# A change to a kernel

A Trainium2 kernel in raw Bass. Each change is traced through the code before it is run; then its result is given, and at the end why.

## The inputs

From the reference program:

~~~python
kernel_name = 'mk_flamingo_gated_d1_seqx_r4_fe80a8'
~~~

The reference program's inputs, by name, type and shape:

~~~text
x: float32 [32, 112, 256]
ctx_1024: float32 [32, 375, 256]
mask_BxS2_bk0: bool [32, 375]
g_xattn: float32 [1]
g_ffn: float32 [1]
L0_xattn_kv_gate: float32 []
L0_xattn_gamma_media: float32 [256]
L0_xattn_beta_media: float32 [256]
L0_xattn_gamma_lat: float32 [256]
L0_xattn_beta_lat: float32 [256]
L0_xattn_Wq: float32 [256, 512]
L0_xattn_Wk: float32 [256, 512]
L0_xattn_Wv: float32 [256, 512]
L0_xattn_Wout: float32 [512, 256]
L0_ffn_conf_w: float32 [8, 256]
L0_ffn_conf_b: float32 [8]
L0_ffn_gate_w: float32 [8, 1024, 256]
L0_ffn_up_w: float32 [8, 1024, 256]
L0_ffn_down_w: float32 [8, 256, 1024]
L0_ffn_wealth: float32 [8]
~~~

## The kernel

This version passes the check below. Parts that the changes do not touch are left out, as marked.

~~~python
from contextlib import ExitStack
import concourse.bass as bass
from concourse import mybir
F32 = mybir.dt.float32
F32R = mybir.dt.float32r
F16 = mybir.dt.float16
I32 = mybir.dt.int32
U8 = mybir.dt.uint8
ALU = mybir.AluOpType
ACT = mybir.ActivationFunctionType
AX = mybir.AxisListType
P = 128
B, S, D = 32, 112, 256
SC = 375
CJ, CP = 3, 125
KD = D // P
H, DH = 8, 64
INNER = H * DH
MB = INNER // P
NK = SC + S + 1
QC = NK
TC = NK + S
KC = 4
KR = NK // KC
E, I = 8, 1024
# ... lines 26 to 29 left out
PQ, PZ, PK, PV_, NPIECE = 0, 2, 4, 4 + MB, 4 + MB + KC
PRO = 2 + NPIECE
QB = MB // 2
SLOT_PIECES = {0: [PQ, PQ + 1], 2: [PK, PK + 1], 3: [PK + 2], 4: [PK + 3, PV_], 5: [PV_ + 1], 6: [PV_ + 2], 7: [PV_ + 3]}
SLOTS = 3
LN_MAX = D ** 0.5
V_TOP = 2.0 ** 13
# ... lines 37 to 43 stand in the diff
WCOL = 3 * KD * I
WG, WU, WD = 0, KD * I, 2 * KD * I
WPB = B // E
WCH = WCOL // WPB
WLD, WAHEAD = 8, 2
# ... lines 49 to 51 left out
def build(nc, x, ctxt, mask, scal, lnw, wqkv, wout, confw, confbw, wffn, out):
    xs = nc.dram_tensor("routed_rows", (XROWS, XW), F32).ap()
    wsp = nc.dram_tensor("split_experts", (E, P, 2, WCOL), F32).ap()
    ctx = ExitStack()
    with ctx:
# ... lines 57 to 63 left out
        scal_sb = sb("scal_sb", [P, 3], F32)
        gates = sb("gates", [P, 2], F32)
# ... lines 66 to 68 left out
        before = sb("before", [1, E, E], F32)
# ... lines 70 to 75 left out
        pad_row_i = sb("pad_row_i", [1, E], I32)
# ... lines 77 to 94 left out
        padrows = sb("padrows", [P, XW], F32)
# ... lines 96 to 105 left out
        wr = sb("wr", [P, 4, KD * INNER], F32, pa)
        wparts = sb("wparts", [P, 2, WCH], F32R, pa)
        ws = sb("ws", [P, 2, 4, KD * INNER], F32R, pa)
        lnv = sb("lnv", [P, 4, KD], F32, pa)
        lnkv = sb("lnkv", [P, 2, KD], F32, pa)
        confT = sb("confT", [P, KD, E], F32, pa)
        confb = sb("confb", [S, 2, E], F32, pa)
        ones = sb("ones", [P, P], F32, pa)
        absln = sb("absln", [P, 4, KD], F32, pa)
        reach = sb("reach", [P, 2, KD], F32, pa)
        vmax = sb("vmax", [P, 1], F32, pa)
        vscale = sb("vscale", [P, 1], F32, pa)
# ... lines 118 to 164 left out
        absw = wparts[:, 0, 0:KD * INNER].bitcast(F32)
        pp = ExitStack()
        simP = [psum(f"simP{i}", [P, 512], pp) for i in range(2)]
        ptP = [psum(f"ptP{i}", [P, KC, P], pp) for i in range(2)]
        oP = psum("oP", [P, INNER], pp)
        fP = [psum(f"fP{i}", [P, 512], pp) for i in range(2)]
# ... lines 171 to 196 left out
        s_wld, s_cld, s_const, s_ident, s_pad0 = sem("s_wld"), sem("s_cld"), sem("s_const"), sem("s_ident"), sem("s_pad0")
        s_abs, s_reach, s_vsum, s_vch = sem("s_abs"), sem("s_reach"), sem("s_vsum"), sem("s_vch")
        s_wsplit, s_wready, s_gate, s_dconst = sem("s_wsplit"), sem("s_wready"), sem("s_gate"), sem("s_dconst")
# ... lines 200 to 207 left out
        s_pthi, s_ptlo, s_pv = sem("s_pthi"), sem("s_ptlo"), sem("s_pv")
# ... lines 209 to 215 left out
        s_order, s_padr, s_tab, s_tabch, s_padw = [sem(n) for n in ("s_order", "s_padr", "s_tab", "s_tabch", "s_padw")]
        s_wld2 = [sem(f"s_wld2_{i}") for i in range(WAHEAD)]
        s_xt = [sem(f"s_xt{i}") for i in range(4)]
# ... lines 219 to 227 left out
        def holds(b, lo, hi):
            return lo <= b <= hi if isinstance(b, int) else True
        def seq(b, n):
            if isinstance(b, int) and b > B - 3 and n >= PK:
                n -= KD
            return b * NPIECE + (PRO + n)
        def zseq(b, k):
            return k if isinstance(b, int) and b == 0 else seq(b - 2, PZ + k)
        block = ctx.enter_context(nc.Block())
        @block.sync
        def _(sp):
            def load_rows(b, p):
                need(sp, s_z, b - 1)
                apart(sp)
                bb = bass.ds(b, 1)
                sp.dma_start(xc[p][:, :, :], ctxt[bb, :, :].rearrange("a (p j) d -> (a p) j d", j=CJ)).then_inc(s_xc[p], 16)
                sp.dma_start(xl[p][:, :], x[bb, :, :].rearrange("a s d -> (a s) d")).then_inc(s_xc[p], 16)
            def load_mask(b, p):
                need(sp, s_madd, b - 1)
                apart(sp)
                sp.dma_start(mraw[p][:, :], mask[bass.ds(b, 1), :].to_broadcast([S, SC])).then_inc(s_mask[p], 16)
            def load_residual(b, p):
                need(sp, s_x1, b - 1)
                apart(sp)
                sp.dma_start(xres[p][:, :], x[bass.ds(b, 1), :, :].rearrange("a s d -> (a s) d")).then_inc(s_xres[p], 16)
            def store_x1(b, p):
                sp.wait_ge(s_x1, b + 1)
# ... lines 255 to 261 stand in the diff
            def put_weights(e, q):
                sp.wait_ge(s_wlo, e * WPB + q + 1)
                apart(sp)
                sp.dma_start(wsp[bass.ds(e, 1), :, :, q * WCH:(q + 1) * WCH].rearrange("a p h c -> (a p) h c"),
                             wparts[:, :, :].bitcast(F32)).then_inc(s_wput, 16)
            def turn_of(b, g, k):
# ... lines 268 to 274 left out
                late = not isinstance(b, int) or b < B + 2
# ... lines 276 to 285 left out
            with sp.Fori(2, E) as g:
# ... lines 287 to 290 left out
            def load_expert(n):
                e = sp.value_load(order_i[0:1, n:n + 1], min_val=0, max_val=E - 1)
                step_ = WCOL // WLD
                for c in range(WLD):
# ... lines 295 to 310 stand in the diff
            for n in range(SLOTS, E):
                last = sp.value_load(tile_end_i[0:1, n - SLOTS:n - SLOTS + 1], min_val=0, max_val=NT)
                sp.wait_ge(s_down, last + 1)
                apart(sp)
                load_expert(n)
            for c in range(WAHEAD):
                sp.wait_ge(s_wld2[c], 16 * WLD // WAHEAD * E)
        @block.gpsimd
        def _(pool):
            nc.gpsimd.memset(ident[:, :], 0.0).then_inc(s_ident, 1)
            nc.gpsimd.memset(ones[:, :], 1.0).then_inc(s_ident, 1)
# ... lines 322 to 330 left out
            nc.gpsimd.memset(padrows[:, :], 0.0).then_inc(s_ident, 1)
# ... lines 332 to 337 left out
            nc.gpsimd.affine_select(out=earlier[:, :], in_=ones[0:S, 0:S], compare_op=ALU.is_gt, fill=0.0,
                                    base=0, pattern=[[1, S]], channel_multiplier=-1).then_inc(s_const, 1)
            pool.wait_ge(s_dconst, 1)
            pool.dma_start(xs[E * CAP:E * CAP + P, :], padrows[:, :]).then_inc(s_pad0, 16)
            pool.dma_start(out[TOK:TOK + P, :], padrows[:, 0:D]).then_inc(s_pad0, 16)
            def rstd(b):
                chain = [0]
                def link(ins):
                    chain[0] += 1
                    ins.then_inc(s_rch, 1)
# ... lines 348 to 358 left out
                nc.gpsimd.tensor_tensor(lat, lat, rs_t[:, 2:3], ALU.mult).then_inc(s_rstd, 1)
            def rows_lo(b, p):
                pool.wait_ge(s_zhi, b + 1)
                apart(pool)
                nc.gpsimd.tensor_tensor(zTs[p][:, 1, :, :], zT[:, :, :], zTs[p][:, 0, :, :].bitcast(F32), ALU.subtract).then_inc(s_zsplit, 1)
            def mask_bias(b, p):
# ... lines 365 to 367 left out
                nc.gpsimd.tensor_scalar(madd[p][:, 0:SC].rearrange("q (j r) -> q j r", j=CJ),
                                        mraw[p][:, :].rearrange("q (r j) -> q j r", j=CJ),
                                        NEG, None, ALU.mult).then_inc(s_madd, 1)
            def rstd1(b):
                pool.wait_ge(s_mv1, b + 1)
                apart(pool)
                nc.gpsimd.tensor_scalar(rs1[:, 0:1], mv1[:, 1:2], EPS, None, ALU.add).then_inc(s_rch1, 1)
# ... lines 375 to 377 left out
            def split_weights(b):
                pool.wait_ge(s_wst, 16 * (b + 1) if isinstance(b, int) else b * 16 + 16)
# ... lines 380 to 384 left out
                nc.gpsimd.tensor_tensor(wparts[:, 1, :], wstage, wparts[:, 0, :].bitcast(F32), ALU.subtract).then_inc(s_wlo, 1)
            def copy_rows(b, p, pair):
                pool.wait_ge(s_z2, b + 1)
                need(pool, s_scat, pair * 64)
                apart(pool)
                nc.gpsimd.tensor_copy(zrow[:, p, 0, 0:D], z2[p][:, :])
                nc.gpsimd.tensor_copy(zrow[:, p, 1, 0:D], z2[p][:, :]).then_inc(s_zcopy, 1)
# ... lines 392 to 397 stand in the diff
                        pool.indirect_dma_start(xs[:, :], bass.IndirectOffsetOnAxis(ap=slot_i[:, c, p:p + 1], axis=0),
                                                zrow[:, p, c, :], None).then_inc(s_scat, 16)
            def load_count(b, p, step):
                return (b // 2 + 1) * step if isinstance(b, int) else (b - p) * (step // 2) + step
            def body(b, p, j=None):
                tail_pair = (b - 1) // 2 if isinstance(b, int) else (j - 1 if p == 0 else j)
                if isinstance(b, int) and B - 2 <= b < B:
# ... lines 405 to 415 left out
                if p == 1 and holds(b, 3, B + 1):
                    scatter((b - 3) // 2 if isinstance(b, int) else j - 1)
# ... lines 418 to 427 left out
            with pool.Fori(1, PAIRS - 2) as j:
# ... lines 429 to 432 left out
            def load_tile(t, k):
                row = pool.value_load(t_row_i[0:1, t:t + 1] if isinstance(t, int) else t_row_i[0:1, bass.ds(t, 1)],
                                      min_val=0, max_val=E * CAP)
                pool.dma_start(xt[k][:, :], xs[bass.ds(row, P), :]).then_inc(s_xt[k], 16)
            def add_tile(t, k):
                pool.wait_ge(s_yw, t + 1)
                apart(pool)
                pool.indirect_dma_start(out[:, :], bass.IndirectOffsetOnAxis(ap=xt[k][:, D:D + 1].bitcast(I32), axis=0),
                                        ysb[k % 2][:, :], None, compute_op=ALU.add).then_inc(s_add, 16)
            def step(t, k):
                if holds(t, 2, NT):
                    pool.wait_ge(s_add, t * 16 - 16)
                    apart(pool)
                if holds(t, 0, NT - 3):
                    load_tile(t + 2, (k + 2) % 4)
                if holds(t, 1, NT):
# ... lines 449 to 455 stand in the diff
            pool.wait_ge(s_x1st[0], 16 * PAIRS)
            pool.wait_ge(s_x1st[1], 16 * PAIRS)
            for t in range(3):
                step(t, t % 4)
            with pool.Fori(0, 14) as j:
                for k in range(4):
                    step(j * 4 + (3 + k), (3 + k) % 4)
            for t in range(59, NT + 1):
                step(t, t % 4)
            pool.wait_ge(s_add, 16 * NT)
        @block.scalar
        def _(act):
            for i in range(3):
                act.dma_start(wr[:, i, :], wqkv[i, :, :]).then_inc(s_wld, 16)
            act.dma_start(wr[:, 3, :], wout[:, :]).then_inc(s_wld, 16)
            act.dma_start(scal_sb[:, :], scal[0:1, :].to_broadcast([P, 3])).then_inc(s_cld, 16)
            act.dma_start(lnv[:, :, :], lnw[:, :, :]).then_inc(s_cld, 16)
            act.dma_start(confT[:, :, :], confw[:, :, :]).then_inc(s_cld, 16)
            act.dma_start(confb[:, :, :].rearrange("p a e -> p (a e)"), confbw[0:1, :].to_broadcast([S, 2 * E])).then_inc(s_cld, 16)
            act.wait_ge(s_cld, 64)
            nc.scalar.activation(gates[:, :], scal_sb[:, 0:2], ACT.Tanh).then_inc(s_gate, 1)
            act.wait_ge(s_reach, 1)
            nc.scalar.activation(absln[:, 0:2, :], lnv[:, 0:2, :], ACT.Abs)
            nc.scalar.activation(absln[:, 2:4, :], lnkv[:, :, :], ACT.Abs)
            act.wait_ge(s_wld, 64)
            nc.scalar.activation(absw, wr[:, 2, :], ACT.Abs).then_inc(s_abs, 1)
            def rows_out(b):
                need(act, s_zsplit, b)
                for k in range(KD):
                    act.wait_ge(s_piece, zseq(b, k) + 1)
                    nc.scalar.activation(zT[:, k, 0:SC], fP[k][:, 0:SC], ACT.Identity,
                                         bias=lnv[:, 1, k:k + 1], scale=lnv[:, 0, k:k + 1]).then_inc(s_phi, 1)
            def rows_hi(b, p):
                act.wait_ge(s_plo, zseq(b, KD - 1) + 1)
# ... lines 490 to 500 left out
            def exps(b, p, h):
                n = b * H + h
# ... lines 503 to 506 left out
            def probs_hi(b, h):
                n = b * H + h
                act.wait_ge(s_pt, n + 1)
                need(act, s_pv, n - 1)
                nc.scalar.activation(pT[h % 2][:, 0, :, 0:S], ptP[h % 2][0:KR, :, 0:S], ACT.Copy, scale=P_TOP).then_inc(s_pthi, 1)
# ... lines 512 to 514 left out
            def norm2_out(b):
                act.wait_ge(s_z2t, b + 1)
                nc.scalar.activation(z2T[:, :, :], z2T_P, ACT.Copy).then_inc(s_z2c, 1)
            def route_exps(pair):
                act.wait_ge(s_lg, pair * 2 + 2)
                nc.scalar.activation(ex[:, :, :], lg[:, :, :], ACT.Exp, scale=-1.0).then_inc(s_rexp, 1)
            def route_gap(pair):
                act.wait_ge(s_oh, pair + 1)
                nc.scalar.activation(gexp[:, :], gap[:, :], ACT.Exp).then_inc(s_gexp, 1)
            def body(b, p, pair=None):
# ... lines 525 to 532 stand in the diff
                        if h == 2:
                            rows_hi(b + 2, p)
                    if holds(b, 0, B - 2):
                        for n in SLOT_PIECES.get(h, []):
                            piece_hi(b + 1, 1 - p, n)
                    if h < 2 and holds(b, 1, B):
                        probs_hi(b - 1, H - 2 + h)
                    if h >= 2 and holds(b, 0, B - 1):
# ... lines 541 to 546 stand in the diff
                            route_exps(pair_)
                        if h == 5:
                            route_gap(pair_)
            rows_out(0)
# ... lines 551 to 559 left out
            with act.Fori(1, PAIRS - 2) as j:
# ... lines 561 to 579 left out
            def step(t, k):
                q = k % 2
                if holds(t, 0, NT - 1):
                    silu(t, 0)
                if holds(t, 1, NT):
                    act_hi(t - 1, 1 - q, 1)
                if holds(t, 0, NT - 2):
                    tile_hi(t + 1, 1 - q)
                if holds(t, 0, NT - 1):
                    silu(t, 1)
                if holds(t, 0, NT - 1):
# ... lines 591 to 600 stand in the diff
            for t in range(3):
                step(t, t % 4)
            with act.Fori(0, 14) as j:
                for k in range(4):
                    step(j * 4 + (3 + k), (3 + k) % 4)
            for t in range(59, NT + 1):
                step(t, t % 4)
        @block.vector
        def _(dve):
# ... lines 610 to 612 left out
            nc.vector.tensor_scalar(reg_off[:, :], iot[0:1, 0:E], float(CAP), None, ALU.mult)
            nc.vector.tensor_copy(tok_id[:, 0:1], iot[0:S, 0:1])
            nc.vector.tensor_scalar(tok_id[:, 1:2], iot[0:S, 0:1], float(S), None, ALU.add)
            nc.vector.tensor_scalar(padrows[:, D:D + 1].bitcast(I32), iot[:, 0:1], float(TOK), None, ALU.add).then_inc(s_dconst, 1)
            for e in range(E):
                nc.vector.memset(regoff_b[:, e:e + 1], float(e * CAP))
# ... lines 619 to 661 stand in the diff
                dve.wait_ge(s_xc[p], load_count(b, p, 32))
                for i in range(CJ):
                    nc.vector.bn_stats(bn[0:CP, i, :], xc[p][:, i, :])
                nc.vector.bn_stats(bn[0:S, 3, :], xl[p][:, :]).then_inc(s_bn, 1)
# ... lines 666 to 671 left out
            def norm_rows(b, p):
                dve.wait_ge(s_rstd, b + 1)
                need(dve, s_piece, 0 if isinstance(b, int) and b == 0 else zseq(b - 1, KD - 1) + 1)
                for i in range(CJ):
                    nc.vector.tensor_scalar(z[0:CP, i, :], xc[p][:, i, :], mv[0:CP, i, 0:1], rs[0:CP, i:i + 1], ALU.subtract, ALU.mult)
                nc.vector.tensor_scalar(z[0:S, 3, :], xl[p][:, :], mv[0:S, 3, 0:1], rs[0:S, 3:4], ALU.subtract, ALU.mult).then_inc(s_z, 1)
            def latents_out(b):
                need(dve, s_zsplit, b)
                for k in range(KD):
                    dve.wait_ge(s_phi, zseq(b, k) + 1)
                    src = fP[k][:, SC:SC + S]
                    nc.vector.tensor_scalar(zT[:, k, SC:SC + S], src, lnkv[:, 0, k:k + 1], lnkv[:, 1, k:k + 1], ALU.mult, ALU.add)
                    nc.vector.tensor_scalar(zT[:, k, QC:QC + S], src, lnv[:, 2, k:k + 1], lnv[:, 3, k:k + 1], ALU.mult, ALU.add).then_inc(s_plo, 1)
            def piece_lo(b, p, n):
# ... lines 686 to 694 left out
                nc.vector.tensor_tensor(o, i, hi, ALU.subtract).then_inc(s_plo, 1)
            def masked_max(b, p, h):
# ... lines 697 to 702 left out
                nc.vector.tensor_tensor_reduce(out=ms[h % 2][:, :], in0=simP[h % 2][0:S, 0:NK], in1=madd[p][:, :], scale=-SCALE,
                                               scalar=3.0e38, op0=ALU.add, op1=ALU.min, accum_out=nmax[p][:, h:h + 1]).then_inc(s_max, 1)
            def probs_lo(b, h):
                n = b * H + h
                dve.wait_ge(s_pthi, n + 1)
                nc.vector.scalar_tensor_tensor(out=pT[h % 2][:, 1, :, 0:S], in0=ptP[h % 2][0:KR, :, 0:S], scalar=P_TOP,
                                               in1=pT[h % 2][:, 0, :, 0:S], op0=ALU.mult, op1=ALU.subtract).then_inc(s_ptlo, 1)
            def heads_out(b, p):
                dve.wait_ge(s_pv, b * H + H)
                nc.vector.reciprocal(rinv[:, :], rsum[p][:, :]).then_inc(s_rinv, 1)
                dve.wait_ge(s_rinv, b + 1)
                need(dve, s_aot, b)
                nc.vector.tensor_tensor(ao[:, :].rearrange("p (h d) -> p h d", h=H), oP[0:S, :].rearrange("p (h d) -> p h d", h=H),
                                        rinv[:, :].unsqueeze(2).to_broadcast([S, H, DH]), ALU.mult).then_inc(s_ao, 1)
            def heads_out_lo(b):
                dve.wait_ge(s_aohi, b + 1)
                nc.vector.tensor_tensor(aoT[:, 1, :, :], aoT_P, aoT[:, 0, :, :].bitcast(F32), ALU.subtract).then_inc(s_aolo, 1)
            def residual(b, p):
# ... lines 721 to 723 left out
                nc.vector.scalar_tensor_tensor(out=x1[p][:, :], in0=y_P, scalar=gates[0:S, 0:1], in1=xres[p][:, :],
                                               op0=ALU.mult, op1=ALU.add).then_inc(s_x1, 1)
# ... lines 726 to 731 left out
            def norm2(b, p):
                dve.wait_ge(s_rs1, b + 1)
                need(dve, s_zcopy, b - 1)
                nc.vector.tensor_scalar(z2[p][:, :], x1[p][:, :], mv1[:, 0:1], rs1[:, 1:2], ALU.subtract, ALU.mult).then_inc(s_z2, 1)
# ... lines 736 to 740 left out
            def after_last(pair):
                need(dve, s_route, pair * RCHAIN + chain[0])
            def link(ins):
                chain[0] += 1
                ins.then_inc(s_route, 1)
            def choose(pair, n):
                if n == 0:
                    chain[0] = 0
                    dve.wait_ge(s_rexp, pair + 1)
# ... lines 750 to 770 left out
                if n == 13:
                    after_last(pair)
                    nc.vector.tensor_tensor(gap[:, :], top[:, 1, :], top[:, 0, :], ALU.subtract)
                    nc.vector.tensor_tensor(both[:, :, :], oh[:, 0, :, :], oh[:, 1, :, :], ALU.add).then_inc(s_oh, 1)
            def route_rank(pair):
                dve.wait_ge(s_rank, pair + 1)
# ... lines 777 to 779 left out
            def route_weights(pair):
                dve.wait_ge(s_gexp, pair + 1)
# ... lines 782 to 789 left out
            def route_place(pair):
                after_last(pair)
                need(dve, s_scat, pair * 64)
                for c, chosen in ((0, tmp), (1, bids)):
                    link(nc.vector.tensor_tensor(chosen[:, :, :], oh[:, c, :, :], slot[:, :, :], ALU.mult))
                    nc.vector.tensor_copy(zrow[:, :, c, D:D + 1].bitcast(I32), tok_id[:, :].unsqueeze(2))
                    nc.vector.tensor_copy(zrow[:, :, c, D + 1:D + 2], wt[:, c, :].unsqueeze(2))
                after_last(pair)
                for c, chosen in ((0, tmp), (1, bids)):
                    link(nc.vector.tensor_reduce(slot_c[:, c, :], chosen[:, :, :], AX.X, ALU.add))
                after_last(pair)
                nc.vector.tensor_copy(slot_i[:, :, :], slot_c[:, :, :]).then_inc(s_slots, 1)
                link(nc.vector.tensor_scalar(tok_id[:, :], tok_id[:, :], float(2 * S), None, ALU.add))
                assert chain[0] == RCHAIN, chain[0]
            def over(ap):
                return ap.unsqueeze(1).to_broadcast([1, E, E])
            def order_experts():
                after_last(PAIRS - 2)
                tlink(nc.vector.scalar_tensor_tensor(out=key[:, :], in0=counts[0:1, :], scalar=float(E), in1=first_pref[0:1, :],
                                                     op0=ALU.mult, op1=ALU.add))
                tlink(nc.vector.tensor_tensor(ahead[:, :, :], over(key[:, :]), key[:, :].unsqueeze(2).to_broadcast([1, E, E]), ALU.is_ge))
                tlink(nc.vector.tensor_reduce(rank[:, :], ahead[:, :, :], AX.X, ALU.add))
                tlink(nc.vector.tensor_tensor(at_place[:, :, :], over(rank[:, :]), want[:, :].unsqueeze(2).to_broadcast([1, E, E]), ALU.is_equal))
                tlink(nc.vector.tensor_tensor(placed[:, :, :], at_place[:, :, :], over(turn[:, 0:E]), ALU.mult))
                tlink(nc.vector.tensor_reduce(order_f[:, :], placed[:, :, :], AX.X, ALU.add))
                nc.vector.tensor_copy(order_i[:, :], order_f[:, :]).then_inc(s_order, 1)
# ... lines 816 to 822 stand in the diff
            def tlink(ins):
                tchain[0] += 1
                ins.then_inc(s_tabch, 1)
                dve.wait_ge(s_tabch, tchain[0])
            def body(b, p, j=None):
                for h in range(H):
                    routing = p == 1 and holds(b, 3, B + 1)
                    if routing:
                        pair_ = (b - 3) // 2 if isinstance(b, int) else j - 1
# ... lines 832 to 834 left out
                            for n in range(done, done + CHOOSE_AT[h][point]):
                                choose(pair_, n)
                    if holds(b, 0, B - 1):
                        masked_max(b, p, h)
# ... lines 839 to 845 stand in the diff
                    if holds(b, 0, B - 2):
                        for n in SLOT_PIECES.get(h, []):
                            piece_lo(b + 1, 1 - p, n)
                    if h == 4 and holds(b, 1, B):
# ... lines 850 to 853 left out
                    if h == 5 and routing:
                        if holds(b, 0, B - 1):
                            dve.wait_ge(s_pthi, b * H + (h - 1))
                        route_rank(pair_)
                    if h < 2 and holds(b, 1, B):
                        probs_lo(b - 1, H - 2 + h)
                    if h >= 2 and holds(b, 0, B - 1):
                        probs_lo(b, h - 2)
# ... lines 862 to 868 stand in the diff
                    if holds(b, 0, B - 4):
                        if h == 3:
                            norm_stats(b + 3, 1 - p)
                        if h == 7:
# ... lines 873 to 876 left out
                        if h == 7:
                            route_place(pair_)
            def logits(b, p, pair):
                dve.wait_ge(s_logit, b + 1)
# ... lines 881 to 889 stand in the diff
                    latents_out(1)
                elif n != PZ + 1:
                    piece_lo(0, 0, n)
# ... lines 893 to 896 left out
            with dve.Fori(1, PAIRS - 2) as j:
# ... lines 898 to 901 left out
            tlink(nc.vector.tensor_tensor(placed[:, :, :], at_place[:, :, :], over(counts[0:1, :]), ALU.mult))
            tlink(nc.vector.tensor_reduce(cnt_p[:, :], placed[:, :, :], AX.X, ALU.add))
            tlink(nc.vector.tensor_scalar(nt_i[:, :], cnt_p[:, :], float(P - 1), None, ALU.add))
            tlink(nc.vector.tensor_scalar(nt_i[:, :], nt_i[:, :], P.bit_length() - 1, None, ALU.arith_shift_right))
            tlink(nc.vector.tensor_copy(nt_f[:, :], nt_i[:, :]))
            tlink(nc.vector.tensor_tensor(nt_cum[:, :, :], before[:, :, :], over(nt_f[:, :]), ALU.mult))
            tlink(nc.vector.tensor_reduce(tile_end[:, :], nt_cum[:, :, :], AX.X, ALU.add))
            tlink(nc.vector.tensor_copy(tile_end_i[:, :], tile_end[:, :]))
            tlink(nc.vector.tensor_tensor(past[:, :, :], turn[:, :].unsqueeze(2).to_broadcast([1, 64, E]),
                                          tile_end[:, :].unsqueeze(1).to_broadcast([1, 64, E]), ALU.is_ge))
            tlink(nc.vector.tensor_reduce(t_exp[:, :], past[:, :, :], AX.X, ALU.add))
# ... lines 913 to 919 left out
            nc.vector.tensor_scalar(t_row_i[:, :], t_row[:, :], float(E * CAP), None, ALU.min).then_inc(s_tab, 1)
            def tile_lo(t, q):
                dve.wait_ge(s_xthi, t + 1)
                nc.vector.tensor_tensor(xT[q][:, 1, :, :], xP[:, :, :], xT[q][:, 0, :, :].bitcast(F32), ALU.subtract).then_inc(s_xtlo, 1)
            def gated(t, i):
                dve.wait_ge(s_silu, t * 2 + (i + 1))
                need(dve, s_at, (t - 1) * 2 + (i + 1))
                nc.vector.tensor_tensor(act_h[i][:, :], uP[i][:, :], sg[i][:, :], ALU.mult).then_inc(s_act, 1)
            def act_lo(t, q, i):
                dve.wait_ge(s_athi, t * 2 + (i + 1))
                nc.vector.tensor_tensor(aT[q][i][:, 1, :, :], aP[i][:, :, :], aT[q][i][:, 0, :, :].bitcast(F32), ALU.subtract).then_inc(s_atlo, 1)
            def step(t, k):
                q = k % 2
                if holds(t, 0, NT - 1):
                    gated(t, 0)
                if holds(t, 1, NT):
                    act_lo(t - 1, 1 - q, 1)
                if holds(t, 0, NT - 2):
                    tile_lo(t + 1, 1 - q)
                if holds(t, 0, NT - 1):
                    gated(t, 1)
                if holds(t, 0, NT - 1):
                    act_lo(t, q, 0)
            dve.wait_ge(s_scat, 64 * PAIRS)
# ... lines 944 to 952 left out
        def _(pe):
            PARTS = [(0, 0), (0, 1), (1, 0)]
            def product(o, lhs, rhs, blocks):
                todo = [(k, a, c) for k in range(blocks) for a, c in PARTS]
                for n, (k, a, c) in enumerate(todo):
                    last = nc.tensor.matmul(o, lhs(k, a), rhs(k, c), start=n == 0, stop=n == len(todo) - 1)
# ... lines 959 to 964 left out
            def rows_T(b):
                pe.wait_ge(s_z, b + 1)
                for k in range(KD):
                    bank_free(zseq(b, k))
                    for i in range(CJ):
                        nc.tensor.transpose(fP[k][:, i * CP:(i + 1) * CP], z[0:CP, i, k * P:(k + 1) * P], ident[0:CP, 0:CP])
                    nc.tensor.transpose(fP[k][:, SC:SC + S], z[0:S, 3, k * P:(k + 1) * P], ident[0:S, 0:S]).then_inc(s_piece, 1)
            def piece(b, p, n):
# ... lines 973 to 976 left out
                if n < PZ:
                    for m in range(QB):
                        c = (n * QB + m) * P
                        last = product(o[:, m * S:(m + 1) * S], lambda k, a: weight(0)[:, a, k, c:c + P],
                                       lambda k, a: zTs[p][:, a, k, QC:QC + S], KD)
                elif n < PV_:
                    m = n - PK
                    last = product(o[:, 0:NK], lambda k, a: weight(1)[:, a, k, m * P:(m + 1) * P],
                                   lambda k, a: zTs[p][:, a, k, 0:NK], KD)
                else:
                    c = n - PV_
                    last = product(o[0:KR, 0:INNER], lambda k, a: zTs[p][:, a, k, c * KR:(c + 1) * KR],
                                   lambda k, a: weight(2)[:, a, k, :], KD)
                last.then_inc(s_piece, 1)
            def sims(b, p, h):
# ... lines 992 to 996 left out
                product(simP[h % 2][0:S, 0:NK], lambda k, a: qT[p][r, a, h // 2, :], lambda k, a: kT[p][r, a, h // 2, :], 1).then_inc(s_sim, 1)
            def probs_T(b, h):
# ... lines 999 to 1001 left out
                for c in range(KC):
                    last = nc.tensor.transpose(ptP[h % 2][0:KR, c, 0:S], pr[h % 2][:, c * KR:(c + 1) * KR], ident[0:S, 0:S])
                last.then_inc(s_pt, 1)
            def values(b, p, h):
# ... lines 1006 to 1010 left out
                product(oP[:, h * DH:(h + 1) * DH], lambda k, a: pT[h % 2][:, a, k, :],
                        lambda k, a: v[p][:, a, k, h * DH:(h + 1) * DH], KC).then_inc(s_pv, 1)
            def heads_T(b):
                pe.wait_ge(s_ao, b + 1)
                need(pe, s_z2c, b)
                for m in range(MB):
                    last = nc.tensor.transpose(aoT_P[:, m, :], ao[:, m * P:(m + 1) * P], ident[0:S, 0:S])
                last.then_inc(s_aot, 1)
            def out_proj(b):
                pe.wait_ge(s_aolo, b + 1)
                wo = ws[:, :, 3, :].rearrange("p h (m d) -> p h m d", m=MB)
                product(y_P, lambda k, a: aoT[:, a, k, :], lambda k, a: wo[:, a, k, :], MB).then_inc(s_y, 1)
            def norm2_T(b, p):
                pe.wait_ge(s_z2, b + 1)
                for k in range(KD):
                    last = nc.tensor.transpose(z2T_P[:, k, :], z2[p][:, k * P:(k + 1) * P], ident[0:S, 0:S])
                last.then_inc(s_z2t, 1)
            def confidences(b):
                pe.wait_ge(s_z2c, b + 1)
                need(pe, s_lg, b)
                for k in range(KD):
                    last = nc.tensor.matmul(lg_P, z2T[:, k, :], confT[:, k, :], start=k == 0, stop=k == KD - 1)
                last.then_inc(s_logit, 1)
            def ranks(b, pair):
                pe.wait_ge(s_oh, pair + 1)
                pe.wait_ge(s_ptlo, b * H + 2 if holds(b, 0, B - 1) else B * H)
                nc.tensor.matmul(rank_P[:, 0:E], earlier[:, :], both[:, 0, :], start=True, stop=True)
                nc.tensor.matmul(rank_P[:, E:2 * E], earlier[:, :], both[:, 1, :], start=True, stop=False)
                nc.tensor.matmul(rank_P[:, E:2 * E], ones[0:S, 0:S], both[:, 0, :], start=False, stop=True)
                nc.tensor.matmul(tot_P, ones[0:S, 0:S], both[:, 0, :], start=True, stop=False)
                nc.tensor.matmul(tot_P, ones[0:S, 0:S], both[:, 1, :], start=False, stop=True).then_inc(s_rank, 1)
            def body(b, p, pair=None):
                for h in range(H):
                    if holds(b, 0, B - 1):
                        sims(b, p, h)
# ... lines 1046 to 1058 stand in the diff
                        ranks(b, (b - 3) // 2 if isinstance(b, int) else pair)
                    if h >= 2 and holds(b, 0, B - 1):
                        probs_T(b, h - 2)
                    if h < 3 and holds(b, 1, B):
# ... lines 1063 to 1084 stand in the diff
            with pe.Fori(1, PAIRS - 2) as j:
                body(j * 2, 0)
                body(j * 2 + 1, 1, j - 1)
            for b in range(B - 4, B + 2):
                body(b, b % 2)
            def tile_T(t, k):
                pe.wait_ge(s_xt[k], t // 4 * 16 + 16 if isinstance(t, int) else (t - k) * 4 + 16)
                need(pe, s_xtlo, t)
                for i in range(KD):
                    last = nc.tensor.transpose(xP[:, i, :], xt[k][:, i * P:(i + 1) * P], ident[:, :])
                last.then_inc(s_xtp, 1)
            def weights_of(slot_, a, off, n):
                return W2[:, bass.ds(slot_, 1), a, off:off + n].rearrange("p s c -> p (s c)")
            def gate_up(t, q, i, slot_):
# ... lines 1099 to 1101 left out
                for o, w in ((gP[i], WG), (uP[i], WU)):
                    last = product(o[:, :], lambda k, a: xT[q][:, a, k, :],
                                   lambda k, a: weights_of(slot_, a, w + k * I + i * 512, 512), KD)
                last.then_inc(s_gu, 1)
            def act_T(t, i):
                pe.wait_ge(s_act, t * 2 + (i + 1))
                need(pe, s_atlo, (t - 1) * 2 + (i + 1))
                for m in range(IB // 2):
                    last = nc.tensor.transpose(aP[i][:, m, :], act_h[i][:, m * P:(m + 1) * P], ident[:, :])
                last.then_inc(s_at, 1)
            def down(t, q, slot_):
                pe.wait_ge(s_atlo, t * 2 + 2)
                need(pe, s_yw, t)
                product(yP[:, :], lambda k, a: aT[q][k // 4][:, a, k % 4, :],
                        lambda k, a: weights_of(slot_, a, WD + k * D, D), IB).then_inc(s_down, 1)
# ... lines 1117 to 1127 stand in the diff
                if holds(t, 0, NT - 2):
                    tile_T(t + 1, (k + 1) % 4)
# ... lines 1130 to 1153 stand in the diff
    from concourse.bass_utils import run_bass_kernel_spmd as run
    nc = bacc.Bacc("TRN2", target_bir_lowering=False, num_devices=1)
    a = {k: np.asarray(w) for k, w in inputs.items()}
    def blocks(w):
# ... lines 1158 to 1160 left out
    vec = lambda name: a[name].reshape(KD, P).T
    data = {
# ... lines 1163 to 1169 left out
        "confw": blocks(a["L0_ffn_conf_w"].T).reshape(P, KD, E),
# ... lines 1171 to 1175 left out
    out = nc.dram_tensor("out", (TOK + P, D), F32, kind="ExternalOutput").ap()
# ... lines 1177 to 1179 left out
~~~

## The check

Each version is built for the chip and then run in the instruction-level simulator with its race detector on. The run must end, and the outputs must be finite and agree with the reference within bounds. A version can fail by a data race, a semaphore race, a deadlock, NaN or inf, wrong values, a read of memory that it has not written, or a refusal by the build. The simulator fills memory that was never written with NaN and refuses most reads of bytes that still belong to an earlier tile. The race detector takes semaphore waits and drains, with what follows from them, as order. Queue order serves between TensorE's matmuls and transposes, except in the row-tile case below; on another engine it does not order a compute instruction's write after an earlier compute instruction's read, whatever the distance. It also counts as data races, when nothing orders them, two engines on one PSUM bank and 32-partition quadrant, reads included; two matmuls from different row tiles of one tiling mode into one bank and quadrant; and two Pool instructions in which different Q7 cores both read or both write the same 16 partitions, the cores being counted from each operand's start partition. A wait on an engine's compute instruction covers its earlier compute instructions. Most reads of SBUF or PSUM bytes last written under another tensor's name are refused, padding included.

## Change 1, to the kernel above

~~~diff
--- before.py
+++ after.py
@@ -37,7 +37,8 @@
 P_TOP = 2.0 ** 12
 TOK = B * S
 PAIRS = B // 2
-CAP = TOK + P
+PADT = -(-(2 * S + P - 1) // P)
+CAP = TOK + PADT * P - 2 * S
 NT = (2 * TOK + E * (P - 1)) // P
 XROWS = E * CAP + P
 XW = D + 2
@@ -255,7 +256,7 @@
                 apart(sp)
                 sp.dma_start(out[bass.ds(b * S, S), :], x1[p][:, :]).then_inc(s_x1st[p], 16)
             def stage_weights(e, q):
-                sp.wait_ge(s_wready, 1)
+                sp.wait_ge(s_wready, 2)
                 need(sp, s_wlo, e * WPB + q)
                 apart(sp)
                 sp.dma_start(wstage, wffn[bass.ds(e, 1), :, q * WCH:(q + 1) * WCH].rearrange("a p c -> (a p) c")).then_inc(s_wst, 16)
@@ -295,16 +296,21 @@
                     need(sp, s_wld2[c % WAHEAD], 16 * (n * WLD // WAHEAD + c // WAHEAD))
                     sp.dma_start(W2[:, n % SLOTS, :, c * step_:(c + 1) * step_].bitcast(F32),
                                  wsp[bass.ds(e, 1), :, :, c * step_:(c + 1) * step_].rearrange("a p h c -> (a p) h c")).then_inc(s_wld2[c % WAHEAD], 16)
+            sp.wait_ge(s_padr, 1)
+            for e in range(E):
+                r = sp.value_load(pad_row_i[0:1, e:e + 1], min_val=0, max_val=E * CAP - PADT * P)
+                sp.dma_start(xs[bass.ds(r, PADT * P), :].rearrange("(j p) w -> p j w", p=P),
+                             padrows[:, :].unsqueeze(1).to_broadcast([P, PADT, XW])).then_inc(s_padw, 16)
             sp.wait_ge(s_order, 1)
             sp.wait_ge(s_wput, 16 * B)
             sp.wait_ge(s_pv, H * (B - 1))
             sp.wait_ge(s_plo, seq(B - 2, NPIECE))
             load_expert(0)
             turn_of(B + 4, E + 1, 0)
-            sp.wait_ge(s_pv, H * B)
-            load_expert(1)
             sp.wait_ge(s_tab, 1)
             sp.wait_ge(s_scat, 64 * PAIRS)
+            sp.wait_ge(s_xt[1], 16)
+            load_expert(1)
             sp.wait_ge(s_x1st[0], 16 * PAIRS)
             sp.wait_ge(s_x1st[1], 16 * PAIRS)
             load_expert(2)
@@ -392,6 +398,8 @@
             def scatter(pair):
                 pool.wait_ge(s_slots, pair + 1)
                 pool.wait_ge(s_zcopy, pair * 2 + 2)
+                if isinstance(pair, int) and pair == PAIRS - 1:
+                    pool.wait_ge(s_padw, 16 * E)
                 apart(pool)
                 for p in range(2):
                     for c in range(2):
@@ -449,7 +457,6 @@
                     add_tile(t - 1, (k - 1) % 4)
             pool.wait_ge(s_tab, 1)
             pool.wait_ge(s_scat, 64 * PAIRS)
-            pool.wait_ge(s_padw, 16 * E)
             pool.wait_ge(s_pad0, 32)
             load_tile(0, 0)
             load_tile(1, 1)
@@ -525,8 +532,6 @@
                 for h in range(H):
                     if h == 4 and holds(b, 1, B):
                         heads_out_hi(b - 1)
-                    if h == 7 and holds(b, 1, B):
-                        norm2_out(b - 1)
                     if holds(b, 0, B - 3):
                         if h == 1:
                             rows_out(b + 2)
@@ -541,6 +546,8 @@
                         probs_hi(b, h - 2)
                     if holds(b, 0, B - 1):
                         exps(b, p, h)
+                    if h == 7 and holds(b, 1, B):
+                        norm2_out(b - 1)
                     if p == 1 and holds(b, 3, B + 1):
                         pair_ = (b - 3) // 2 if isinstance(b, int) else pair
                         if h == 1:
@@ -591,10 +598,6 @@
                     act_hi(t, q, 0)
                 if holds(t, 1, NT):
                     weigh(t - 1, (k - 1) % 4)
-            act.wait_ge(s_padr, 1)
-            for e in range(E):
-                r = act.value_load(pad_row_i[0:1, e:e + 1], min_val=0, max_val=E * CAP - P)
-                act.dma_start(xs[bass.ds(r, P), :], padrows[:, :]).then_inc(s_padw, 16)
             act.wait_ge(s_tab, 1)
             act.wait_ge(s_scat, 64 * PAIRS)
             tile_hi(0, 0)
@@ -619,43 +622,6 @@
                 nc.vector.memset(first_pref[:, e:e + 1], float(E - e))
                 nc.vector.memset(want[:, e:e + 1], float(ORDER[e] + 1))
             nc.vector.memset(region[:, E:E + 1], float(E * CAP))
-            dve.wait_ge(s_cld, 64)
-            nc.vector.tensor_scalar(lnkv[:, :, :], lnv[:, 2:4, :], scal_sb[:, 2:3], None, ALU.mult).then_inc(s_reach, 1)
-            dve.wait_ge(s_wld, 64)
-            for i in (0, 1, 3):
-                last = nc.vector.tensor_copy(ws[:, 0, i, :], wr[:, i, :])
-            last.then_inc(s_wsplit, 1)
-            dve.wait_ge(s_wsplit, 1)
-            for i in (0, 1, 3):
-                nc.vector.tensor_tensor(ws[:, 1, i, :], wr[:, i, :], ws[:, 0, i, :].bitcast(F32), ALU.subtract)
-            dve.wait_ge(s_abs, 1)
-            def vlink(n, ins):
-                ins.then_inc(s_vch, 1)
-                dve.wait_ge(s_vch, n)
-            vlink(1, nc.vector.scalar_tensor_tensor(out=reach[:, 0, :], in0=absln[:, 0, :], scalar=LN_MAX, in1=absln[:, 1, :],
-                                                    op0=ALU.mult, op1=ALU.add))
-            vlink(2, nc.vector.scalar_tensor_tensor(out=reach[:, 1, :], in0=absln[:, 2, :], scalar=LN_MAX, in1=absln[:, 3, :],
-                                                    op0=ALU.mult, op1=ALU.add))
-            vlink(3, nc.vector.tensor_tensor(reach[:, 0, :], reach[:, 0, :], reach[:, 1, :], ALU.max))
-            for k in range(KD):
-                vlink(4 + k, nc.vector.tensor_scalar(absw[:, k * INNER:(k + 1) * INNER], absw[:, k * INNER:(k + 1) * INNER],
-                                                     reach[:, 0, k:k + 1], None, ALU.mult))
-            dve.wait_ge(s_vsum, 1)
-            vlink(6, nc.vector.tensor_reduce(vmax[:, :], fP[0][:, 0:INNER], AX.X, ALU.max))
-            vlink(7, nc.vector.tensor_scalar(vmax[:, :], vmax[:, :], 1e-30, None, ALU.max))
-            vlink(8, nc.vector.tensor_scalar(vmax[:, :].bitcast(I32), vmax[:, :].bitcast(I32), 0x7F800000, None, ALU.bitwise_and))
-            vlink(9, nc.vector.reciprocal(vscale[:, :], vmax[:, :]))
-            vlink(10, nc.vector.tensor_scalar(vscale[:, :], vscale[:, :], V_TOP, None, ALU.mult))
-            vlink(11, nc.vector.tensor_scalar(wr[:, 2, :], wr[:, 2, :], vscale[:, :], None, ALU.mult))
-            nc.vector.tensor_copy(ws[:, 0, 2, :], wr[:, 2, :]).then_inc(s_wsplit, 1)
-            dve.wait_ge(s_wsplit, 2)
-            nc.vector.tensor_tensor(ws[:, 1, 2, :], wr[:, 2, :], ws[:, 0, 2, :].bitcast(F32), ALU.subtract)
-            dve.wait_ge(s_gate, 1)
-            vlink(12, nc.vector.tensor_scalar(vmax[:, :], vmax[:, :], 1.0 / (V_TOP * P_TOP), None, ALU.mult))
-            nc.vector.tensor_scalar(gates[:, 0:1], gates[:, 0:1], vmax[:, :], None, ALU.mult).then_inc(s_wready, 1)
-            dve.wait_ge(s_wready, 1)
-            dve.wait_ge(s_const, 1)
-            dve.wait_ge(s_gate, 1)
             def load_count(b, p, step):
                 return (b // 2 + 1) * step if isinstance(b, int) else (b - p) * (step // 2) + step
             def norm_stats(b, p):
@@ -816,7 +782,6 @@
                 tlink(nc.vector.tensor_tensor(placed[:, :, :], at_place[:, :, :], over(reg_off[:, :]), ALU.mult))
                 tlink(nc.vector.tensor_reduce(region[:, 0:E], placed[:, :, :], AX.X, ALU.add))
             def pad_rows():
-                after_last(PAIRS - 1)
                 tlink(nc.vector.tensor_tensor(pad_row_f[:, :], counts[0:1, :], reg_off[:, :], ALU.add))
                 nc.vector.tensor_copy(pad_row_i[:, :], pad_row_f[:, :]).then_inc(s_padr, 1)
             tchain = [0]
@@ -839,7 +804,7 @@
                     if h == 3 and holds(b, 1, B):
                         heads_out(b - 1, 1 - p)
                     choose_some(0)
-                    if h == 0 and holds(b, 2, B + 1):
+                    if h == 1 and holds(b, 2, B + 1):
                         logits(b - 2, p, (b - 2) // 2 if isinstance(b, int) else j - 1)
                     if h == 1 and holds(b, 0, B - 3):
                         latents_out(b + 2)
@@ -862,7 +827,6 @@
                     choose_some(2)
                     if h == 5 and isinstance(b, int) and b == B - 1:
                         order_experts()
-                    if h == 5 and isinstance(b, int) and b == B + 1:
                         pad_rows()
                     if h == 5 and holds(b, 1, B):
                         residual(b - 1, 1 - p)
@@ -881,9 +845,46 @@
                 need(dve, s_rexp, pair)
                 nc.vector.tensor_tensor(lg[:, p, :], lg_P, confb[:, 0, :], ALU.add).then_inc(s_lg, 1)
             norm_stats(0, 0)
+            dve.wait_ge(s_cld, 64)
+            nc.vector.tensor_scalar(lnkv[:, :, :], lnv[:, 2:4, :], scal_sb[:, 2:3], None, ALU.mult).then_inc(s_reach, 1)
+            dve.wait_ge(s_wld, 64)
+            for i in (0, 1, 3):
+                last = nc.vector.tensor_copy(ws[:, 0, i, :], wr[:, i, :])
+            last.then_inc(s_wsplit, 1)
             norm_rows(0, 0)
+            dve.wait_ge(s_wsplit, 1)
+            for i in (0, 1, 3):
+                last = nc.vector.tensor_tensor(ws[:, 1, i, :], wr[:, i, :], ws[:, 0, i, :].bitcast(F32), ALU.subtract)
+            last.then_inc(s_wready, 1)
             latents_out(0)
+            dve.wait_ge(s_abs, 1)
+            def vlink(n, ins):
+                ins.then_inc(s_vch, 1)
+                dve.wait_ge(s_vch, n)
+            vlink(1, nc.vector.scalar_tensor_tensor(out=reach[:, 0, :], in0=absln[:, 0, :], scalar=LN_MAX, in1=absln[:, 1, :],
+                                                    op0=ALU.mult, op1=ALU.add))
+            vlink(2, nc.vector.scalar_tensor_tensor(out=reach[:, 1, :], in0=absln[:, 2, :], scalar=LN_MAX, in1=absln[:, 3, :],
+                                                    op0=ALU.mult, op1=ALU.add))
+            vlink(3, nc.vector.tensor_tensor(reach[:, 0, :], reach[:, 0, :], reach[:, 1, :], ALU.max))
+            for k in range(KD):
+                vlink(4 + k, nc.vector.tensor_scalar(absw[:, k * INNER:(k + 1) * INNER], absw[:, k * INNER:(k + 1) * INNER],
+                                                     reach[:, 0, k:k + 1], None, ALU.mult))
             norm_stats(1, 1)
+            dve.wait_ge(s_vsum, 1)
+            vlink(6, nc.vector.tensor_reduce(vmax[:, :], simP[0][:, 0:INNER], AX.X, ALU.max))
+            vlink(7, nc.vector.tensor_scalar(vmax[:, :], vmax[:, :], 1e-30, None, ALU.max))
+            vlink(8, nc.vector.tensor_scalar(vmax[:, :].bitcast(I32), vmax[:, :].bitcast(I32), 0x7F800000, None, ALU.bitwise_and))
+            vlink(9, nc.vector.reciprocal(vscale[:, :], vmax[:, :]))
+            vlink(10, nc.vector.tensor_scalar(vscale[:, :], vscale[:, :], V_TOP, None, ALU.mult))
+            vlink(11, nc.vector.tensor_scalar(wr[:, 2, :], wr[:, 2, :], vscale[:, :], None, ALU.mult))
+            nc.vector.tensor_copy(ws[:, 0, 2, :], wr[:, 2, :]).then_inc(s_wsplit, 1)
+            dve.wait_ge(s_wsplit, 2)
+            nc.vector.tensor_tensor(ws[:, 1, 2, :], wr[:, 2, :], ws[:, 0, 2, :].bitcast(F32), ALU.subtract)
+            dve.wait_ge(s_gate, 1)
+            vlink(12, nc.vector.tensor_scalar(vmax[:, :], vmax[:, :], 1.0 / (V_TOP * P_TOP), None, ALU.mult))
+            nc.vector.tensor_scalar(gates[:, 0:1], gates[:, 0:1], vmax[:, :], None, ALU.mult).then_inc(s_wready, 1)
+            dve.wait_ge(s_wready, 2)
+            dve.wait_ge(s_const, 1)
             norm_rows(1, 1)
             for n in range(NPIECE):
                 if n == PZ:
@@ -1046,13 +1047,15 @@
                     if holds(b, 1, B):
                         if h == 4:
                             heads_T(b - 1)
-                        if h == 5:
-                            out_proj(b - 1)
+                        if h == 7:
+                            norm2_T(b - 1, 1 - p)
                     if h == 1 and holds(b, 0, B - 3):
                         rows_T(b + 2)
                     if holds(b, 0, B - 2):
                         for n in SLOT_PIECES.get(h, []):
                             piece(b + 1, 1 - p, n)
+                    if h == 5 and holds(b, 1, B):
+                        out_proj(b - 1)
                     if h < 2 and holds(b, 1, B):
                         probs_T(b - 1, H - 2 + h)
                     if h == 5 and p == 1 and holds(b, 3, B + 1):
@@ -1063,22 +1066,21 @@
                         values(b - 1, 1 - p, H - 3 + h)
                     if h >= 3 and holds(b, 0, B - 1):
                         values(b, p, h - 3)
-                    if holds(b, 1, B):
-                        if h == 6:
-                            norm2_T(b - 1, 1 - p)
-                        if h == 7:
-                            confidences(b - 1)
+                    if h == 0 and holds(b, 2, B + 1):
+                        confidences(b - 2)
             pe.wait_ge(s_const, 1)
+            rows_T(0)
             pe.wait_ge(s_vch, 5)
             for k in range(KD):
-                last = nc.tensor.matmul(fP[0][:, 0:INNER], ones[:, :], absw[:, k * INNER:(k + 1) * INNER], start=k == 0, stop=k == KD - 1)
+                last = nc.tensor.matmul(simP[0][:, 0:INNER], ones[:, :], absw[:, k * INNER:(k + 1) * INNER], start=k == 0, stop=k == KD - 1)
             last.then_inc(s_vsum, 1)
             pe.wait_ge(s_wready, 1)
-            rows_T(0)
             for n in range(NPIECE):
                 if n == PZ:
                     rows_T(1)
                 elif n != PZ + 1:
+                    if n == PV_:
+                        pe.wait_ge(s_wready, 2)
                     piece(0, 0, n)
             body(0, 0)
             body(1, 1)
@@ -1117,11 +1119,13 @@
             def expert_of(t):
                 ap = t_exp_i[0:1, t:t + 1] if isinstance(t, int) else t_exp_i[0:1, bass.ds(t, 1)]
                 return pe.value_load(ap, min_val=0, max_val=E - 1)
-            def step(t, k, e, slot_, last_slot):
+            def weights_there(e, parts):
+                for c in range(WAHEAD):
+                    pe.wait_ge(s_wld2[c], e * (16 * WLD // WAHEAD) + 16 * parts // WAHEAD)
+            def step(t, k, e, slot_, last_e, last_slot):
                 q = k % 2
                 if holds(t, 0, NT - 1):
-                    for c in range(WAHEAD):
-                        pe.wait_ge(s_wld2[c], e * (16 * WLD // WAHEAD) + 16 * WLD // WAHEAD)
+                    weights_there(e, -(-WLD * WD // WCOL))
                     gate_up(t, q, 0, slot_)
                 if holds(t, 1, NT):
                     act_T(t - 1, 1)
@@ -1130,24 +1134,26 @@
                 if holds(t, 0, NT - 1):
                     gate_up(t, q, 1, slot_)
                 if holds(t, 1, NT):
+                    weights_there(last_e, WLD)
                     down(t - 1, 1 - q, last_slot)
                 if holds(t, 0, NT - 1):
                     act_T(t, 0)
-            def steps(last_slot, turns):
+            def steps(last_e, turns):
+                last_slot = None if last_e is None else last_e % SLOTS
                 for t, k in turns:
                     e = slot_ = None
                     if holds(t, 0, NT - 1):
                         e = expert_of(t)
                         slot_ = e % SLOTS
-                    step(t, k, e, slot_, last_slot)
-                    last_slot = slot_
+                    step(t, k, e, slot_, last_e, last_slot)
+                    last_e, last_slot = e, slot_
             pe.wait_ge(s_tab, 1)
             tile_T(0, 0)
             pe.sem_inc(s_down, 1)
             steps(None, [(t, t % 4) for t in range(3)])
             with pe.Fori(0, 14) as j:
-                steps(expert_of(j * 4 + 2) % SLOTS, [(j * 4 + (3 + k), (3 + k) % 4) for k in range(4)])
-            steps(expert_of(58) % SLOTS, [(t, t % 4) for t in range(59, NT + 1)])
+                steps(expert_of(j * 4 + 2), [(j * 4 + (3 + k), (3 + k) % 4) for k in range(4)])
+            steps(expert_of(58), [(t, t % 4) for t in range(59, NT + 1)])
 def kernel(**inputs):
     import numpy as np
     import concourse.bacc as bacc
~~~

### Trace

1. Hunks in order.
- CAP and PADT change; XROWS follows.
- `stage_weights` waits s_wready 2.
- SP takes over the pad DMAs (padrows to xs, s_padr, s_padw), and `load_expert(1)` moves behind s_tab, s_scat and s_xt[1].
- Pool waits s_padw before the last scatter instead of before `load_tile(0, 0)`.
- ACT: norm2_out goes behind exps at h=7; the pad DMAs are gone.
- DVE: the setup block is spread among norm_stats, norm_rows and latents_out; pad_rows moves to b=B-1 without its after_last; logits moves from h=0 to h=1.
- PE: norm2_T to the start of h=7, out_proj behind the pieces, confidences to h=0 of the next body, vsum into simP[0], s_wready waited at 1 and then 2.
- PE expert steps: the weight wait is split by chunk.

2. Capacity. 2S=224, so PADT = ceil(351/128) = 3 and CAP = 3584+384-224 = 3744. The pad start is e*CAP + count after pairs 0..14, and that count is at most 3360. The last start is 7*3744+3360 = 29568, which equals E*CAP-384, the declared max_val. The write ends at 29952, where the pad0 rows begin. No overlap and nothing out of bounds.

3. Do 384 rows suffice? Pair 15 adds at most 224 rows to one expert, and rounding up to a tile adds at most 127, giving 351. Row r+128j+p carries id TOK+p, so any 128 consecutive rows have distinct pad ids. The Trainium skill's DMA page warns that repeated indices in one accumulating scatter lose additions; here none repeat within a tile. Source and destination are both [128, 3, 258], with the partition in dim 0.

4. Are the pads ordered with the scatters? Pair 15's scatter comes from the body with b=33, an int, so `pool.wait_ge(s_padw, 16 * E)` runs before it. Eight DMAs share s_padw, but only the full 128 is waited for. Pair 14's scatter may still fly, yet its rows lie below the count, provided counts already includes pair 14. In DVE's h=5, `route_rank(pair_)` for (31-3)//2=14 precedes order_experts, whose `after_last(PAIRS - 2)` waits for the chain so far. The update of counts itself is in lines left out; tot_P is finished under s_rank, on which route_rank waits. The later table code reads final counts: route_place(15) has waited after_last(15) by then.

5. Does SP see complete padrows? The DVE write precedes s_padr's increment on the same engine, and the DMA on Pool that reads it waits s_dconst too. s_padr follows s_order directly on DVE, and SP waited s_order at this place anyway, so no new cycle arises there.

6. `load_expert(1)`: s_tab follows heads_out(31), which waited s_pv 256, so the removed wait is implied. s_xt[1] reaches 16 from `load_tile(1, 1)`, which needs s_tab, s_scat and pad0, not slot 1. A later load into xt[1] follows PE's use of the first, so it cannot stand in for it.

7. Setup on DVE. `lnkv` is written, then latents_out(0) reads it on the same engine; `dve.wait_ge(s_wsplit, 1)` between them is met by a later DVE instruction and covers the write. The splits for i=0,1,3 read ws[:,0] after that same wait. absln and absw come under s_abs. wr[:,2] and ws[:,0,2] are chained by vch 11 and s_wsplit 2. The final `dve.wait_ge(s_wready, 2)` precedes norm_rows(1, 1).

8. Cycle in setup? PE: s_const, then rows_T(0), which needs s_z 1. DVE gives that after bn and Pool's rstd. ACT's rows_out(0) follows absw, which needs s_reach and s_wld only. latents_out(0) then gets s_phi, DVE reaches vch 5, PE runs vsum, and DVE goes on. norm_stats(1, 1) stands before s_vsum and needs s_xc[1] = 32. If SP staged weights before loading rows 1, its wait for 2 would lock. SP's prologue is left out; load_rows(1) itself has no prior wait on s_z, but its place is not visible.

9. vsum in simP[0]: all 512 columns fit in one bank. DVE reads it before s_wready 2, and PE waits 2 at n=8, before any sims. Matmul with start=True then overwrites. Pieces 0..7 use ws 0 and 1, finished at s_wready 1; V weights wait for 2, and out_proj comes later still. absw lies in wparts, and staging now waits for 2, after vsum and the last read of wr.

10. rows_T(1) at n=2 needs s_z 2, which norm_rows(1, 1) gives after s_wready 2. vsum was issued earlier on PE, so no cycle.

11. Body, z2T: norm2_out(x) writes z2T after s_z2t x+1. norm2_T(x) is at h=7 of body x+1, while confidences(x-1) is at h=0 of that body, so PE's later increment covers the read.

12. lg_P and its possible bank neighbours: logits(x-1) is now at h=1 of body x+1. heads_T(x) at h=4 waits s_ao x+1, whose producer on DVE at h=3 follows logits. confidences waits s_z2c, after ACT's read of z2T_P, and s_lg. out_proj waits s_aolo and norm2_T waits s_z2. Were all of these views in one bank, every access would be ordered. The declarations are left out.

13. Cycle in h=7? PE's norm2_T now comes after sims(b, 7). It formerly preceded them, so DVE's norm2 cannot depend on them. ACT's norm2_out stands after exps(b, 7), fed by sims and masked_max, and nothing in that chain needs z2c before the next h=0. out_proj still precedes ranks at h=5, and from PE residual needs only s_y.

14. Choosing: choose(pair, 0) waits s_rexp, from ACT at h=1, which needs logits at DVE's h=1. `choose_some(0)` precedes logits in that slot; if CHOOSE_AT put step 0 there, DVE would lock. The table is left out. At h=2, or at a later point of h=1, it is sound. Last trip: confidences(31) and logits(31) run at b=33, and route_exps(15) waits s_lg 32.

15. Expert weights: step_=768 and parts = ceil(8*4096/6144) = 6, hence e*64+48 on each semaphore. Chunks 0..5 cover columns to 4608, beyond 4096. Each semaphore has one chunk in flight, by `need(sp, s_wld2[c % WAHEAD], ...)`, so 48 means three landed. down waits e*64+64 for last_e. At t=0 down is skipped; at t=3 last_e is expert_of(2); at t=59, expert_of(58); at t=63, tile 62's expert.

16. Weighing: no printed line yields a failure. The remaining risks are a deadlock from CHOOSE_AT or from SP's prologue, and the unseen update of counts. The riskiest new access is the early pad write over rows that pair 15 later fills, closed by `pool.wait_ge(s_padw, 16 * E)`. The forecast is a pass.

Verdict before the run: it passes the check (chance of passing: 77 in 100).

### Result

The version passed the check.

## Why change 1 passed

A near version failed with a semaphore race:

~~~text
SemaphoreRace: PE (I-7320) waits for semaphore $173 s_wld2_0 >= 40, which can be met by SP (I-563) (incremented it to 16), SP (I-574) (incremented it to 32), SP (I-586) (incremented it to 48) and also by SP (I-563) (incremented it to 16), SP (I-574) (incremented it to 32), SP (I-586) (incremented it to 48), SP (I-598) (incremented it to 64): on hardware the wait may pass after either.
~~~

From that version to this one:

~~~diff
--- before.py
+++ after.py
@@ -1126,5 +1126,5 @@
                 q = k % 2
                 if holds(t, 0, NT - 1):
-                    weights_there(e, WLD * WD // WCOL)
+                    weights_there(e, -(-WLD * WD // WCOL))
                     gate_up(t, q, 0, slot_)
                 if holds(t, 1, NT):
~~~

The place easiest to break is the split weight wait. Gate and up weights fill columns 0 to 4095, since `WD` is 4096. Each of the 8 chunks of `W2` is 768 columns wide, so chunk 5 covers 3840 to 4607 and six chunks must land. `-(-WLD * WD // WCOL)` gives 6, and `weights_there` then waits for `e*64+48` on both semaphores, which is three whole DMAs each. `need(sp, s_wld2[c % WAHEAD], ...)` keeps one chunk in flight per semaphore. `down` waits for `last_e*64+64`, all eight chunks.

The near version floors 32768/6144 to 5, and `16 * parts // WAHEAD` makes 40. The message shows that wait on `s_wld2_0` between 32 and 48, met after either the third or the fourth increment. A value of 40 falls inside the third chunk's sixteen single increments. The message supplies the semaphore race. The Trainium skill's DMA page supplies the rule that only the full 16 means landed, and that an intermediate value does not tell which bytes have. Chunk 4 (columns 3072 to 3839) is the third on `s_wld2_0`, and `gate_up` with `i=0` reads 3072 to 3583 of it. Stale weights on a chip are likely, not run.

The trace in hindsight. The forecast was right. Step 15 decided it: ceil(8*4096/6144) = 6, `e*64+48` on each semaphore, three whole chunks, and `last_e` carried to `down`. It did not ask what a floor would do, but its count of columns to 4608 already closes that risk. Three steps rested on left-out lines: 8 on SP's prologue, 14 on `CHOOSE_AT`, 4 on the update of `counts`; 12 supposed shared banks without the declarations. The pass settles in the simulator that neither the prologue nor `CHOOSE_AT` locks, and that no order in 4 or 12 failed on this input. It settles nothing about the chip.

To carry over. When a wait for all DMA chunks is split into a wait for the chunks that a reader needs, round the count up to cover the last column read, and check that each semaphore's threshold is a whole number of 16-step completions.
